# A change to a kernel

A Trainium2 kernel in raw Bass. Each change is traced through the code before it is run; then its result is given, and at the end why.

## The inputs

The reference program's inputs, by name, type and shape:

~~~text
x: float32 [4, 512, 128]
ctx_1024: float32 [4, 154, 128]
mask_BxS2_ff1: float32 [4, 154]
mask_Bx1xSxS2_ff0: float32 [4, 1, 512, 154]
L0_xattn_wq: float32 [128, 128]
L0_xattn_wk: float32 [128, 128]
L0_xattn_wv: float32 [128, 128]
L0_xattn_wo: float32 [128, 128]
L0_xattn_bo: float32 [128]
L0_xattn_ln_gamma: float32 [128]
L0_xattn_ln_beta: float32 [128]
L1_xattn_sa_wq: float32 [128, 128]
L1_xattn_sa_bq: float32 [128]
L1_xattn_sa_wk: float32 [128, 128]
L1_xattn_sa_bk: float32 [128]
L1_xattn_sa_wv: float32 [128, 128]
L1_xattn_sa_bv: float32 [128]
L1_xattn_sa_wo: float32 [128, 128]
L1_xattn_sa_bo: float32 [128]
L1_xattn_ca_wq: float32 [128, 128]
L1_xattn_ca_bq: float32 [128]
L1_xattn_ca_wk: float32 [128, 128]
L1_xattn_ca_bk: float32 [128]
L1_xattn_ca_wv: float32 [128, 128]
L1_xattn_ca_bv: float32 [128]
L1_xattn_ca_wo: float32 [128, 128]
L1_xattn_ca_bo: float32 [128]
L1_xattn_ln1_g: float32 [128]
L1_xattn_ln1_b: float32 [128]
L1_xattn_ln2_g: float32 [128]
L1_xattn_ln2_b: float32 [128]
L1_xattn_ln3_g: float32 [128]
L1_xattn_ln3_b: float32 [128]
L1_xattn_router_w: float32 [128, 8]
L1_xattn_router_b: float32 [8]
L1_xattn_e_w1: float32 [8, 128, 512]
L1_xattn_e_b1: float32 [8, 512]
L1_xattn_e_w2: float32 [8, 512, 128]
L1_xattn_e_b2: float32 [8, 128]
L2_xattn_ln1_g: float32 [128]
L2_xattn_ln1_b: float32 [128]
L2_xattn_ln2_g: float32 [128]
L2_xattn_ln2_b: float32 [128]
L2_xattn_ln3_g: float32 [128]
L2_xattn_ln3_b: float32 [128]
L2_xattn_a1_wq: float32 [128, 128]
L2_xattn_a1_wk: float32 [128, 128]
L2_xattn_a1_wv: float32 [128, 128]
L2_xattn_a1_wo: float32 [128, 128]
L2_xattn_a1_bo: float32 [128]
L2_xattn_a2_wq: float32 [128, 128]
L2_xattn_a2_wk: float32 [128, 128]
L2_xattn_a2_wv: float32 [128, 128]
L2_xattn_a2_wo: float32 [128, 128]
L2_xattn_a2_bo: float32 [128]
L2_xattn_ff_w1: float32 [128, 1024]
L2_xattn_ff_b1: float32 [1024]
L2_xattn_ff_w2: float32 [512, 128]
L2_xattn_ff_b2: float32 [128]
L2_xattn_d_q1: float32 [1]
L2_xattn_d_k1: float32 [1]
L2_xattn_d_v1: float32 [1]
L2_xattn_d_w1: float32 [1]
L2_xattn_d_q2: float32 [1]
L2_xattn_d_k2: float32 [1]
L2_xattn_d_v2: float32 [1]
L2_xattn_d_w2: float32 [1]
L3_xattn_ln1_w: float32 [128]
L3_xattn_ln2_w: float32 [128]
L3_xattn_Wq: float32 [128, 1024]
L3_xattn_Wk: float32 [128, 256]
L3_xattn_Wv: float32 [128, 256]
L3_xattn_Wo: float32 [1024, 128]
L3_xattn_Wgate: float32 [128, 512]
L3_xattn_Wup: float32 [128, 512]
L3_xattn_Wdown: float32 [512, 128]
~~~

## The kernel

This version passes the check below. Parts that the changes do not touch are left out, as marked.

~~~python
import concourse.bass as bass
import numpy as np
from concourse import mybir
from contextlib import ExitStack
B, TOKENS, CTX, D = 4, 512, 154, 128
P = 128
HEADS, HD = 16, 8
TILES = TOKENS // P
CTX_TAIL = CTX - P
GQ_HEADS, KV_HEADS, GQ_HD = 16, 4, 64
EXPERTS, FF = 8, 512
CH = FF // P
ROUND = 1.5 * 2.0 ** 23
HALF_ROUND = 1024.0
LOWEST = -1.0e30
GROUPS = HEADS // 4
PAIRS = HEADS // 2
SLOTS = 12
CODE_SLOTS = 8
STEPS = 32
QUANT_LAG, GROUPED_LAG = 3, 2
GROUPED = 16
COLS = ["L1_xattn_sa_bq", "L1_xattn_sa_bk", "L1_xattn_ca_bq", "L1_xattn_ca_bk",
        "L0_xattn_ln_gamma", "L0_xattn_ln_beta", "L1_xattn_ln1_g", "L1_xattn_ln1_b", "L1_xattn_ln2_g",
        "L1_xattn_ln2_b", "L2_xattn_ln1_g", "L2_xattn_ln1_b", "L2_xattn_ln2_g", "L2_xattn_ln2_b",
        "L2_xattn_ln3_g", "L2_xattn_ln3_b", "L3_xattn_ln1_w", "L3_xattn_ln2_w"]
ROWS = ["L1_xattn_sa_bv", "L1_xattn_ca_bv",
# ... lines 28 to 30 left out
ATTN_WEIGHTS = [pre + w for pre in ("L0_xattn_", "L1_xattn_sa_", "L1_xattn_ca_", "L2_xattn_a1_", "L2_xattn_a2_")
                for w in ("wq", "wk", "wv", "wo")]
STEPS_SIZES = ["L2_xattn_d_q1", "L2_xattn_d_k1", "L2_xattn_d_v1", "L2_xattn_d_w1",
               "L2_xattn_d_q2", "L2_xattn_d_k2", "L2_xattn_d_v2", "L2_xattn_d_w2"]
Q_TERMS = [0, 0, 1, 0, 2, 1, 1, 2]
K_TERMS = [0, 1, 0, 2, 0, 1, 2, 1]
STACK = len(Q_TERMS) * HD
STAGES = 9
L0, SELF, CROSS, MOE, QSELF, QCROSS, FF0, GQA, FF1 = range(STAGES)
EXACT_UNITS, QUANT_UNITS = range(0, 12), range(16, 24)
def stage(u):
    return u // B
def seq(u):
    return u % B
def is_cross(u):
    return stage(u) in (L0, CROSS, QCROSS)
def is_causal(u):
    return stage(u) == SELF
def exact_steps(u):
    return [(c, n) for c in range(PAIRS) for n in range(2 if is_cross(u) else TILES)]
def exact_batches(u):
    out = []
    for g in range(GROUPS):
        if is_cross(u):
            out.append((g, [[(j, 0, 0, 0)] for j in range(4)] + [[(None, 1, 0, 0)]]))
        else:
            out.append((g, [[(j, 0, 0, 0)] for j in range(4)]))
            out.append((g, [[(j, 1, P, 0), (j, 3, 3 * P, 3 * P)] for j in range(4)]))
            out.append((g, [[(j, 2, 2 * P, 0), (j + 1, 2, 2 * P, 2 * P)] for j in (0, 2)]))
    return out
STEP_BASE, BLOCKS, BATCHES, BATCH_BASE, FIRST_SLOT = {}, [], [], {}, {}
# ... lines 62 to 70 left out
EXACT_STEPS = steps_so_far
EXACT_SLOTS = len(BLOCKS)
PER = {u: (5 if is_cross(u) else 10) for u in EXACT_UNITS}
PER_GROUP = {u: len(exact_steps(u)) // GROUPS for u in EXACT_UNITS}
def next_group(u, g):
    return (u, g + 1) if g + 1 < GROUPS else (u + 1, 0) if u + 1 in EXACT_UNITS else None
def steps_in_slot(w):
    u, g = BLOCKS[w][:2]
    n = (w - FIRST_SLOT[u]) % PER[u]
    to = next_group(u, g)
    if to is None:
        return []
    v, h = to
    a, b = (min(PER_GROUP[v], PER_GROUP[v] * m // (PER[u] - 3)) for m in (n, n + 1))
    return [(v, h * PER_GROUP[v] + i) for i in range(a, b)]
def weigh_in_slot(w):
    if w >= 2 and (w - 1 == EXACT_SLOTS or w - 1 < EXACT_SLOTS and BLOCKS[w - 2][2] != BLOCKS[w - 1][2]):
        return BLOCKS[w - 2][2]
    return None
QUANT_BASE, QUANT_STEPS = {}, []
# ... lines 91 to 94 left out
QUANT_LAST = {QUANT_BASE[u + 1] + QUANT_LAG + 1: u for u in QUANT_UNITS}
def quant_step(n):
    u, n = QUANT_STEPS[n]
    return (u, n // 4, n % 2, 2 * (n // 2 % 2), 2) if is_cross(u) else (u, n // 8, n % 2, n // 2 % 4, 1)
def at(table, slot, *items):
    table.setdefault(slot, []).extend(items)
def schedule():
    exact, moe, quant, ff0, gqa, ff1 = {}, {}, {}, {}, {}, {}
    before = [("ctx", 0), ("x", 0), ("pads", 0), ("K", 0), ("Q", 0), ("kt", 0)]
    for u in EXACT_UNITS:
        f, per, nxt = FIRST_SLOT[u], PER[u], u + 1
# ... lines 106 to 157 left out
    for u in QUANT_UNITS:
        f, per = QUANT_BASE[u], QUANT_BASE[u + 1] - QUANT_BASE[u]
        if u == 16:
            for slot, name in ((0, "M4a"), (2, "M4b"), (4, "M5a"), (6, "M5b"), (8, "H")):
                at(quant, f + slot, (name, u - 1))
        else:
            for slot, name in zip((5, 6, 8) if per == 16 else (6, 8, 10), "WMH"):
                at(quant, f + slot, (name, u - 1))
        if u + 1 in QUANT_UNITS:
            for slot, name in zip((9, 11, 12) if per == 16 else (14, 18, 22), "QKV"):
                at(quant, f + slot, (name, u + 1))
    for slot, *items in ((0, ("W", 23), ("zg", 24)), (1, ("gK", 28, 0)), (2, ("M", 23)), (3, ("gK", 28, 1)), (4, ("H", 23)),
# ... lines 170 to 172 left out
        at(ff0, slot, *items)
    def queries(v, first, places):
        for n, place in enumerate(places):
            yield place, "gqb" if n % 2 else "gqa", v, first + n // 2
# ... lines 177 to 205 left out
SCHEDULE = schedule()
BEFORE, EXACT_ITEMS, MOE_ITEMS, QUANT_ITEMS, FF0_ITEMS, GQA_ITEMS, FF1_ITEMS, AFTER = SCHEDULE
THROUGH_MISC = {"ctx": 1, "x": 1, "K": 1, "Q": 1, "V": 1, "tops": 1, "N1": 1, "N2": 1,
                "W": 1, "H": 1, "cnc": 1, "R1": 1, "C": 1, "B": 1, "gK": 1, "gV": 1, "gqa": 1, "gqb": 1, "gt": 1, "Wt": 1}
def count_items():
    misc, m = {}, 0
    for table in SCHEDULE:
        for slot in sorted(table):
            for item in table[slot]:
                misc[item] = m
                m += THROUGH_MISC.get(item[0], 0)
        if table is BEFORE:
            misc[("tops", 0, 0)] = m
            m += 1
    return misc
MISC = count_items()
def out_of(*item):
    return MISC[item] + THROUGH_MISC[item[0]]
def norm_index(u, second=False):
    return u if u < 12 else 12 + 2 * (u - 12) + second if u < 16 else u + 4
HT_SCALE = ["L0_xattn_ln_gamma", "L1_xattn_ln1_g", "L1_xattn_ln2_g", "L2_xattn_ln1_g",
            "L2_xattn_ln2_g", "L2_xattn_ln3_g", "L3_xattn_ln1_w", "L3_xattn_ln2_w"]
HT_BIAS = ["L0_xattn_ln_beta", "L1_xattn_ln1_b", "L1_xattn_ln2_b", "L2_xattn_ln1_b",
           "L2_xattn_ln2_b", "L2_xattn_ln3_b"]
POST_NORMS = ["L0_xattn_ln_gamma", "L1_xattn_ln1_g", "L1_xattn_ln2_g", "L1_xattn_ln3_g"]
POST_BIAS = ["L0_xattn_ln_beta", "L1_xattn_ln1_b", "L1_xattn_ln2_b", "L1_xattn_ln3_b"]
NEXT_BIAS = ["L1_xattn_sa_bo", "L1_xattn_ca_bo", None, "L2_xattn_a1_bo", "L2_xattn_a2_bo", "L2_xattn_ff_b2"]
def build(nc, io, out):
    fp32, bf16, fp16, u32 = mybir.dt.float32, mybir.dt.bfloat16, mybir.dt.float16, mybir.dt.uint32
    ALU, ACT, AX = mybir.AluOpType, mybir.ActivationFunctionType, mybir.AxisListType
    ctx = ExitStack()
    with ctx:
        def sb(name, shape, dt=fp32):
            return ctx.enter_context(nc.sbuf_tensor(name, shape, dt))
        def sem(name):
            return ctx.enter_context(nc.semaphore(name))
        ident = sb("ident", [P, P])
        ident_half = sb("ident_half", [P, P], fp16)
        ident_bf = sb("ident_bf", [P, P], bf16)
        causalT = sb("causalT", [P, P], bf16)
        causal = sb("causal", [P, P], bf16)
# ... lines 247 to 297 left out
        arena = sb("arena", [P, 28992])
        def place(area, at):
            def put(shape, dt=fp32):
                size = int(np.prod(shape[1:])) * (4 if dt in (fp32, u32) else 2)
                size4 = (size + 3) // 4
                flat = area[:, at[0] // 4:at[0] // 4 + size4]
                at[0] += 4 * size4
                if dt != fp32:
                    flat = flat.bitcast(dt)
                flat = flat[:, 0:int(np.prod(shape[1:]))]
                names = "abcdef"[:len(shape) - 1]
                if len(shape) == 2:
                    return flat
                sizes_of = {n: z for n, z in zip(names[1:], shape[2:])}
                return flat.rearrange("p (" + " ".join(names) + ") -> p " + " ".join(names), **sizes_of)
            return put
        put = place(late, [0])
        k_half = put([P, 2, 2, PAIRS, TOKENS], bf16)
        put = place(late, [0])
        e_w1, e_w2 = put([P, EXPERTS, FF]), put([P, EXPERTS, CH, D])
        put = place(late, [0])
# ... lines 319 to 323 left out
        put = place(arena, [0])
# ... lines 325 to 343 left out
        put = place(arena, [0])
        e_h = put([P, 2, CH, TOKENS])
        quant_at = [16384]
        put = place(arena, quant_at)
        qT_codes, k4_codes = put([P, 2, TOKENS], bf16), put([P, 2, 4, TOKENS], bf16)
        v_quant, v_quant_tail = put([P, 2, TILES, HEADS, 32], bf16), put([P, 2, HEADS, 32], bf16)
        probs, codes = put([P, 2, 2, TOKENS]), put([P, 2, 2, TOKENS], fp16)
        pT_codes = put([P, CODE_SLOTS, TILES, 2 * P], bf16)
        q_round, k_round, v_round = put([P, TOKENS]), put([P, TOKENS]), put([P, TILES, D])
        ff_at = quant_at[0]
        put = place(arena, [ff_at])
        ff_h, ff_g = put([P, 2, CH, TOKENS]), put([P, 2, TOKENS])
        put = place(arena, [0])
        gq_oT = put([P, GQ_HEADS // 2, TOKENS])
        gq_qT, gq_kT = put([P, 2, GQ_HEADS // 2, TOKENS]), put([P, 2, KV_HEADS, CTX])
        gq_v, turn, k_turn = put([P, 2, 2, KV_HEADS * GQ_HD]), put([P, 2, TOKENS]), put([P, 2, CTX])
        gq_p = put([P, 2, 4, P])
        gqa_at = [ff_at]
        put = place(arena, gqa_at)
        gq_pT, gq_pT_tail = put([P, 2, 4, TOKENS]), put([P, 2, TOKENS])
        gq_exp_p, shifted, mask_add = put([P, 3, 4, CTX]), put([P, 3, 4, CTX]), put([P, 2, TILES, CTX])
        gq_p_tail = put([P, 2, TILES, 4, 32])
        score = [ctx.enter_context(nc.psum_tensor(f"score{i}", [P, 2, 512], fp32)) for i in range(2)]
        trans = [ctx.enter_context(nc.psum_tensor(f"trans{i}", [P, 512], fp32)) for i in range(2)]
        acc = ctx.enter_context(nc.psum_tensor("acc", [P, 512], fp32))
        misc = ctx.enter_context(nc.psum_tensor("misc", [P, 512], fp32))
        misc_t = misc[:, :].rearrange("p (t d) -> p t d", t=TILES)
        up_bank = [score[0][:, 0, :], score[0][:, 1, :], score[1][:, 0, :], score[1][:, 1, :]]
        scratch = {side: nc.dram_tensor(f"{side}_terms", [2 * HD, 3, PAIRS, TOKENS], bf16)
                   for side in "qk"}
        k_terms_ctx = nc.dram_tensor("k_terms_ctx", [2 * HD, 3, PAIRS, P + 32], bf16)
# ... lines 375 to 426 left out
        quant_top = sem("quant_top")
        quant_top_scaled = sem("quant_top_scaled")
        quant_exp = sem("quant_exp")
        quant_inv = sem("quant_inv")
        codes_ready = sem("codes_ready")
        codes_raised = sem("codes_raised")
        codes_copied = sem("codes_copied")
        pair_weighed = sem("pair_weighed")
        gate_raised = sem("gate_raised")
# ... lines 436 to 446 left out
        gq_inv = sem("gq_inv")
        gq_p_ready = sem("gq_p_ready")
        gq_p_raised = sem("gq_p_raised")
# ... lines 450 to 452 left out
        def whole(t):
            return t[tuple(slice(None) for _ in t.shape)]
        def col(name):
            n = COLS.index(name)
            return cols[:, n:n + 1]
        def row_all(name):
            return rows[:, ROWS.index(name):ROWS.index(name) + 1, :].to_broadcast([P, TILES, D])
        def w_of(u, n):
            at = 4 * (stage(u) if stage(u) < MOE else stage(u) - 1) + n
            return attn_w[:, at, :]
# ... lines 463 to 466 left out
        SEQUENCE_LOADS = 9
        with nc.Block() as once:
# ... lines 469 to 477 left out
            def _(sp):
                for dst, src in loads:
                    sp.dma_start(dst, src).then_inc(weights_in, 16)
# ... lines 481 to 498 left out
            @once.gpsimd
            def _(pool):
                nc.gpsimd.memset(ctx_in, 0.0)
                nc.gpsimd.memset(pad_col, 1.0).then_inc(ctx_in_cleared, 1)
# ... lines 503 to 512 left out
                nc.gpsimd.memset(ones_tail, 0.0).then_inc(cleared, 1)
                pool.wait_ge(cleared, 3)
                wide = v_cols.rearrange("p t (a i j) c -> p (t a) i j c", i=2, j=4)
                for i in range(2):
                    nc.gpsimd.memset(wide[:, :, i, :, 16 + HD * i:16 + HD * (i + 1)], 1.0)
            @once.vector
            def _(dve):
# ... lines 520 to 528 left out
                    for i in range(2):
                        at_col = i * (P + HD) + 32 * j + 16
                        nc.vector.memset(v_tail[rows_j, :, at_col:at_col + HD], 1.0)
                nc.vector.tensor_copy(ident_half[:, :], ident[:, :])
                nc.vector.tensor_copy(ident_bf[:, :], ident[:, :])
                nc.vector.tensor_copy(causal[:, :], causal_f)
                nc.vector.tensor_copy(causalT[:, :], causalT_f)
# ... lines 536 to 546 left out
        with nc.Block() as block:
            @block.sync
            def _(sp):
                for dst, src in [(e_b2[:, :], io["L1_xattn_e_b2"]), (ff_w1[:, :], io["L2_xattn_ff_w1"]),
                                 (ff_w2[:, :, :], io["L2_xattn_ff_w2"].rearrange("(c p) d -> p c d", p=P))]:
                    sp.dma_start(dst, src).then_inc(ff_in, 16)
                for u in EXACT_UNITS:
                    width = P + 32 if is_cross(u) else TOKENS
                    keys = (k_half_ctx if is_cross(u) else k_half)[:, u % 2, :, :, :]
                    for side, terms, done, stacked in (("k", K_TERMS, k_out, k_stacked), ("q", Q_TERMS, q_out, q_stacked)):
                        wide = width if side == "k" else TOKENS
                        terms_of = (k_terms_ctx if side == "k" and is_cross(u) else scratch[side]).ap()
                        sp.wait_ge(parts_ready, 2 * u + (1 if side == "k" else 2))
                        if u:
                            sp.wait_ge(stacked, 16 * 2 * len(terms) * u)
                        for t in range(3):
                            sp.dma_start(terms_of[:, t, :, :].rearrange("r c k -> c r k"), parts[side][:, t, 0:wide])                                .then_inc(done, 16)
                        sp.wait_ge(done, 48 * (u + 1))
                        if u >= 2:
                            sp.wait_ge(scoresT_ready, FIRST_SLOT[u - 1])
                        if u == SELF * B and side == "k":
                            sp.wait_ge(k_half_cleared, 1)
                        for s in range(2):
                            for n, term in enumerate(terms):
                                r = slice(s * STACK + n * HD, s * STACK + (n + 1) * HD)
                                dst = keys[r, s, :, :] if side == "k" else q_stack[r, u % 2, :, :]
                                sp.dma_start(dst, terms_of[s * HD:(s + 1) * HD, term, :, :]).then_inc(stacked, 16)
                    if u == 9:
                        sp.dma_start(e_w1, io["L1_xattn_e_w1"].rearrange("e d f -> d e f")).then_inc(expert_in, 16)
                        sp.dma_start(e_w2, io["L1_xattn_e_w2"].rearrange("e (c p) d -> p e c d", p=P))\
                            .then_inc(expert_in, 16)
                sp.wait_ge(down_raised, EXPERTS * B)
                for dst, src in [(rope, io["rope"]), (gq_wk, io["wk"]), (gq_wk_rot, io["wk_rot"]),
                                 (gq_wv, io["L3_xattn_Wv"]), (gq_wq, io["L3_xattn_Wq"]), (gq_wq_rot, io["wq_rot"]),
                                 (gq_wo, io["L3_xattn_Wo"].rearrange("(c p) d -> p c d", p=P)),
                                 (w_gate, io["L3_xattn_Wgate"]), (w_up, io["L3_xattn_Wup"]),
                                 (w_down, io["L3_xattn_Wdown"].rearrange("(c p) d -> p c d", p=P))]:
                    sp.dma_start(dst, src).then_inc(gqa_in, 16)
                for b in range(B):
                    if b >= 2:
                        sp.wait_ge(gq_top, GROUPED * (b - 1))
                    sp.dma_start(mask_add[:, b % 2, :, :],
                                 mask_dram[slice(b, b + 1), :, :, :].rearrange("a p t k -> p (a t) k"))\
                        .then_inc(mask_in[b], 16)
                for b in range(B):
                    sp.wait_ge(ff_added, B + b + 1)
                    sp.dma_start(out_dram[slice(b, b + 1), :, :, :].rearrange("a p t d -> p (a t) d"),
                                 y[:, (FF1 * B + b) % 2, :, :]).then_inc(out_written[b], 16)
                for b in range(B):
                    sp.wait_ge(out_written[b], 16)
            @block.tensor
            def _(pe):
                def to_misc(m):
                    if m:
                        pe.wait_ge(misc_read, m)
                def raise_context(src):
                    nc.tensor.transpose(misc[:, 0:P], src[:, 0, :], ident[:, :])
                    return nc.tensor.transpose(misc[:, P:CTX], src[0:CTX_TAIL, 1, :], ident[0:CTX_TAIL, 0:CTX_TAIL])
                def raise_tiles(src):
                    for t in range(TILES):
                        ins = nc.tensor.transpose(misc[:, t * P:(t + 1) * P], src[:, t, :], ident[:, :])
                    return ins
                def wait_features(u):
                    pe.wait_ge(misc_read, out_of("x", u) if stage(u) == L0 else out_of("H", u - B))
                def item(name, u, n=None):
# ... lines 612 to 625 left out
                    elif name == "K":
                        if is_cross(u):
                            pe.wait_ge(misc_read, out_of("ctx", b))
                            ins = nc.tensor.matmul(misc[:, 0:CTX], w_of(u, 1), ctxT[:, b, :], start=True, stop=True)
                        else:
# ... lines 631 to 817 left out
                def up(n):
                    e, c = n // CH % EXPERTS, n % CH
                    if n >= 4:
                        pe.wait_ge(up_done, n - 3)
                    b = n // CH // EXPERTS
                    if e == 0:
                        pe.wait_ge(misc_read, out_of("H", 8 + b))
                    nc.tensor.matmul(up_bank[n % 4], e_w1[:, e, c * P:(c + 1) * P], hT[:, b, :], start=True, stop=True)\
                        .then_inc(up_raised, 1)
                def down(n, half):
                    e = n % EXPERTS
                    if half == 0:
                        pe.wait_ge(up_done, (n + 1) * CH)
                        if n >= 2:
                            pe.wait_ge(down_added, n - 1)
                    for t in (2 * half, 2 * half + 1):
                        for c in range(CH):
                            ins = nc.tensor.matmul(trans[n % 2][:, t * D:(t + 1) * D], e_h[:, n % 2, c, t * P:(t + 1) * P],
                                                   e_w2[:, e, c, :], start=(c == 0), stop=(c == CH - 1))
                    if half:
                        ins.then_inc(down_raised, 1)
# ... lines 839 to 851 left out
                def scores_quant(i):
                    u, t, a, h, heads = quant_step(i)
                    n = CTX if is_cross(u) else TOKENS
                    if i == QUANT_BASE[u]:
                        pe.wait_ge(q_coded, u - 15)
                        pe.wait_ge(k_coded, u - 15)
                    if i >= 2:
                        pe.wait_ge(quant_exp, i - 1)
                    for z in range(heads):
                        for j in range(2):
                            r = 32 * (2 * a + j)
                            ins = nc.tensor.matmul(score[i % 2][:, j, z * n:(z + 1) * n],
                                                   qT_codes[r:r + 32, u % 2, t * P:(t + 1) * P],
                                                   k4_codes[r:r + 32, u % 2, h + z, 0:n], start=True, stop=True)
                    ins.then_inc(quant_scored, 1)
                def raise_codes(i):
                    u, t, a, h, heads = quant_step(i)
                    pe.wait_ge(codes_ready, i + 1)
                    if i >= 2:
                        pe.wait_ge(codes_copied, i - 1)
                    for k in range(TILES):
                        first = k % 2 * CTX + k // 2 * P if is_cross(u) else k * P
                        for j in range(2):
                            of = slice((2 * k + j) * P, (2 * k + j + 1) * P)
                            ins = nc.tensor.transpose(trans[i % 2][:, :].bitcast(fp16)[:, of],
                                                      codes[:, i % 2, j, first:first + P], ident_half[:, :])
                    ins.then_inc(codes_raised, 1)
                def weigh_pair(n):
                    u, t, _, first, heads = quant_step(2 * n)
                    pe.wait_ge(codes_copied, 2 * n + 2)
                    if 2 * n == QUANT_BASE[u]:
                        pe.wait_ge(v_coded, u - 15)
                        if u > 16:
                            pe.wait_ge(oT_ready, u - 16)
                    tiles = 2 if is_cross(u) else TILES
                    for z in range(heads):
                        i = first + z
                        for k in range(tiles):
                            vals = v_quant_tail[:, u % 2, :, :] if is_cross(u) and k else v_quant[:, u % 2, k, :, :]
                            for j in range(4):
                                ins = nc.tensor.matmul(acc[32 * j:32 * j + 32, P * t:P * (t + 1)], vals[:, 4 * j + i, :],
                                                       pT_codes[:, (2 * n + j // 2) % CODE_SLOTS, heads * k + z,
                                                                j % 2 * P:(j % 2 + 1) * P],
                                                       start=(i == 0 and k == 0), stop=(i == 3 and k == tiles - 1))
                    ins.then_inc(pair_weighed, 1)
                pe.wait_ge(up_done, EXPERTS * B * CH)
                pe.wait_ge(down_added, EXPERTS * B)
                for i in range(len(QUANT_STEPS) + QUANT_LAG + 1):
                    if i < len(QUANT_STEPS):
                        scores_quant(i)
                    if 0 <= i - QUANT_LAG < len(QUANT_STEPS):
                        raise_codes(i - QUANT_LAG)
                    if i > QUANT_LAG and (i - QUANT_LAG) % 2 == 0:
                        weigh_pair((i - QUANT_LAG) // 2 - 1)
                    for it in QUANT_ITEMS.get(i, ()):
                        item(*it)
                def feed_forward(first, items, w_g, w_u, w_d):
                    def downs(k):
                        n = k + first // CH
                        pe.wait_ge(ff_h_ready, (n + 1) * CH)
                        if n % B >= 2:
                            pe.wait_ge(ff_added, n - 1)
                        for t in range(TILES):
                            for c in range(CH):
                                ins = nc.tensor.matmul(trans[n % 2][:, t * D:(t + 1) * D],
                                                       ff_h[:, n % 2, c, t * P:(t + 1) * P], w_d[:, c, :],
                                                       start=(c == 0), stop=(c == CH - 1))
                        ins.then_inc(ff_down_raised, 1)
                    for s in range(B * CH):
                        n, k, c = first + s, s // CH, s % CH
                        if c == 0:
                            pe.wait_ge(misc_read, out_of("H", (20 if first == 0 else 28) + k))
                        if s >= 2:
                            pe.wait_ge(gate_ready, n - 1)
# ... lines 926 to 934 left out
                    downs(B - 1)
                pe.wait_ge(codes_copied, len(QUANT_STEPS))
                pe.wait_ge(quant_exp, len(QUANT_STEPS))
                feed_forward(0, FF0_ITEMS, ff_w1[:, FF:], ff_w1[:, 0:FF], ff_w2)
                def scores_grouped(i):
# ... lines 940 to 952 left out
                def raise_probs(v):
                    pe.wait_ge(gq_p_ready, v + 1)
                    if v >= 2:
                        pe.wait_ge(gq_copied["act" if v % 2 else "dve"], v // 2)
                    for h in range(4):
                        ins = nc.tensor.transpose(trans[v % 2][:, h * P:(h + 1) * P], gq_p[:, v % 2, h, :], ident[:, :])
                    ins.then_inc(gq_p_raised, 1)
# ... lines 960 to 1001 left out
            def _(act):
                def tail_four(src, done):
                    nc.scalar.copy(ctxT_tail4[:, :, 0:CTX_TAIL],
                                   src.unsqueeze(1).to_broadcast([P, 4, CTX_TAIL])).then_inc(tail4_ready, 1)
# ... lines 1006 to 1073 left out
                def copy_acc(u, half):
                    act.wait_ge(weighed, BATCH_BASE[u] + (2 if is_cross(u) else 6) * (half + 1))
                    if half == 0 and u:
                        act.wait_ge(misc_raised, out_of("N2", u - 1))
                    nc.scalar.copy(acc_sb[half], acc[:, :]).then_inc(acc_copied, 1)
# ... lines 1079 to 1099 left out
                def expert(n):
                    act.wait_ge(up_raised, n + 1)
                    e = n // CH
                    if e >= 2:
                        act.wait_ge(down_raised, e - 1)
                    nc.scalar.activation(e_h[:, e % 2, n % CH, :], up_bank[n % 4], ACT.Gelu,
                                         bias=b1_cols[:, n % (EXPERTS * CH):n % (EXPERTS * CH) + 1]).then_inc(up_done, 1)
# ... lines 1107 to 1115 left out
                def of_step(z, i):
                    u, t, a, h, heads = quant_step(i)
                    z = z[:, :].rearrange("p (t x j i) -> p t x j i", x=2, j=2, i=4)[:, t, a, :, h:h + heads]
                    return z if heads > 1 else z.rearrange("p j i -> p (j i)")
                for i in range(len(QUANT_STEPS)):
# ... lines 1121 to 1124 left out
                    nc.scalar.activation(of_step(minus_top, i), of_step(top_score, i), ACT.Copy,
                                         scale=exp_scale[:, of:of + 1]).then_inc(quant_top_scaled, 1)
                    if i >= 2:
                        act.wait_ge(codes_ready, i - 1)
                    act.wait_ge(quant_top_scaled, i + 1)
                    for j in range(2):
                        for z in range(heads):
                            at_col = t * HEADS + 4 * (2 * a + j) + h + z
                            of = slice(z * width, (z + 1) * width)
                            ins = nc.scalar.activation(probs[:, i % 2, j, of], score[i % 2][:, j, of], ACT.Exp,
                                                       bias=minus_top[:, at_col:at_col + 1],
                                                       scale=exp_scale[:, stage(u) - QSELF:stage(u) - QSELF + 1],
                                                       accum_out=total[:, at_col:at_col + 1])
                    ins.then_inc(quant_exp, 1)
                    for it in QUANT_ITEMS.get(i, ()):
                        item(*it)
                def gates(first, items, func):
                    for s in range(B * CH):
                        n, c = first + s, s % CH
                        act.wait_ge(gate_raised, n + 1)
                        if n >= 2:
                            act.wait_ge(ff_h_ready, n - 1)
                        bias = ffb_cols[:, CH + c:CH + c + 1] if first == 0 else 0.0
                        nc.scalar.activation(ff_g[:, n % 2, :], score[0][:, n % 2, :], func, bias=bias)\
                            .then_inc(gate_ready, 1)
                        for it in items.get(s, ()):
                            item(*it)
                gates(0, FF0_ITEMS, ACT.Gelu)
                def copy_probs(v):
                    act.wait_ge(gq_p_raised, v + 1)
                    g, t = v // TILES, v % TILES
                    if g >= 2:
                        act.wait_ge(gq_weighed, 2 * g - 2)
                    nc.scalar.copy(gq_pT[:, g % 2, :, t * P:(t + 1) * P],
                                   trans[v % 2][:, :].rearrange("p (h q) -> p h q", h=4)).then_inc(gq_copied["act"], 1)
                for i in range(GROUPED * B + 8):
                    if i < GROUPED * B:
# ... lines 1162 to 1187 left out
            def _(dve):
                order = [0]
                def then(ins):
                    order[0] += 1
                    ins.then_inc(dve_order, 1)
                    dve.wait_ge(dve_order, order[0])
# ... lines 1194 to 1222 left out
                def split(side, width):
                    src, p3 = {"q": q_full, "k": k_full}[side], parts[side]
                    then(nc.vector.tensor_tensor(src[:, 0:width], src[:, 0:width], p3[:, 0, 0:width], ALU.subtract))
                    then(nc.vector.tensor_copy(p3[:, 1, 0:width], src[:, 0:width]))
                    nc.vector.tensor_tensor(p3[:, 2, 0:width], src[:, 0:width], p3[:, 1, 0:width], ALU.subtract)\
                        .then_inc(parts_ready, 1)
                def spread_values(u, dst, src, i, j=None):
                    r = slice(src.start_partition(), src.start_partition() + src.shape[0])
                    def heads(z):
                        z = z.rearrange("p (a i j d) -> p a i j d", a=2, i=2, j=4)
                        return z[:, :, i, :, :] if j is None else z[:, :, :, j, :]
                    if stage(u) == L0:
                        return nc.vector.tensor_copy(dst, heads(src))
                    name = ("L1_xattn_sa_bv", "L1_xattn_ca_bv")[stage(u) - 1]
                    return nc.vector.tensor_tensor(dst, heads(src), heads(rows[r, ROWS.index(name), :]), ALU.add)
                def rounded(dst, src, size, rows_n=P):
                    then(nc.vector.tensor_scalar(dst, src, inv_sizes[0:rows_n, size:size + 1], ROUND, ALU.mult, ALU.add))
                    then(nc.vector.tensor_scalar(dst, dst, ROUND - 128.0, ROUND + 127.0, ALU.max, ALU.min))
# ... lines 1241 to 1449 left out
                def top_exact(u, i):
                    c, n = exact_steps(u)[i]
                    at_step = STEP_BASE[u] + i
                    dve.wait_ge(scores_ready, at_step + 1)
                    tops = minus_top[:, :].rearrange("p (t h) -> p h t", h=HEADS)[:, 2 * c:2 * c + 2, :]
                    if is_cross(u):
                        dst = tops[:, :, 2 * n:2 * n + 2]
                        src = score[at_step % 2][:, :, 0:2 * CTX].rearrange("p s (j k) -> p s j k", j=2)
                    else:
                        dst, src = tops[:, :, n], score[at_step % 2][:, :, 0:P * (n + 1)]
                    nc.vector.tensor_reduce(dst, src, axis=AX.X, op=ALU.max, negate=True).then_inc(top_ready, 1)
                def split_tops(u, g):
                    tops = minus_top[:, :].rearrange("p (t h) -> p t h", h=HEADS)[:, :, 4 * g:4 * g + 4]
                    to = top_cols[:, g % 2, :, :, :]
                    dve.wait_ge(top_ready, STEP_BASE[u] + PER_GROUP[u] * (g + 1))
                    if GROUPS * u + g >= 2:
                        two_before = GROUPS * u + g - 2
                        dve.wait_ge(misc_raised, out_of("tops", two_before // GROUPS, two_before % GROUPS))
                    then(nc.vector.tensor_copy(to[:, :, :, 0], tops))
                    then(nc.vector.tensor_tensor(top_left, tops, to[:, :, :, 0], ALU.subtract))
                    then(nc.vector.tensor_copy(to[:, :, :, 1], top_left))
                    nc.vector.tensor_tensor(to[:, :, :, 2], top_left, to[:, :, :, 1], ALU.subtract).then_inc(top_split, 1)
                for it in BEFORE[0]:
                    item(*it)
# ... lines 1474 to 1498 left out
                def of_step(z, i):
                    u, t, a, h, heads = quant_step(i)
                    z = z[:, :].rearrange("p (t x j i) -> p t x j i", x=2, j=2, i=4)[:, t, a, :, h:h + heads]
                    return z if heads > 1 else z.rearrange("p j i -> p (j i)")
                def copy_codes(i):
                    dve.wait_ge(codes_raised, i + 1)
                    if i >= CODE_SLOTS:
                        dve.wait_ge(pair_weighed, (i - CODE_SLOTS) // 2 + 1)
                    nc.vector.tensor_scalar(pT_codes[:, i % CODE_SLOTS, :, :].rearrange("p k q -> p (k q)"),
                                            trans[i % 2][:, :].bitcast(fp16)[:, 0:2 * P * TILES],
                                            -HALF_ROUND, 255.0, ALU.add, ALU.min).then_inc(codes_copied, 1)
                quant_steps = len(QUANT_STEPS)
                for i in range(quant_steps + QUANT_LAG + 2):
                    if i < quant_steps:
                        src = score[i % 2][:, :, :]
                        if is_cross(QUANT_STEPS[i][0]):
                            src = src[:, :, 0:2 * CTX].rearrange("p j (z k) -> p j z k", z=2)
                        dve.wait_ge(quant_scored, i + 1)
                        nc.vector.tensor_reduce(of_step(top_score, i), src, axis=AX.X, op=ALU.max,
                                                negate=True).then_inc(quant_top, 1)
                    if 1 <= i < quant_steps + 1:
                        t, v_ = of_step(total, i - 1), of_step(inv_total, i - 1)
                        dve.wait_ge(quant_exp, i)
                        if is_cross(QUANT_STEPS[i - 1][0]):
                            then(nc.vector.tensor_scalar(t, t, sizes[:, 7:8], None, ALU.mult))
# ... lines 1524 to 1526 left out
                    if i in QUANT_LAST:
                        u = QUANT_LAST[i]
                        dve.wait_ge(pair_weighed, QUANT_BASE[u + 1] // 2)
                        of = stage(u) - QSELF
                        nc.vector.tensor_scalar(oT[:, :], acc[:, :], out_scale[:, of:of + 1], None, ALU.mult)\
                            .then_inc(oT_ready, 1)
                    for it in QUANT_ITEMS.get(i, ()):
                        item(*it)
                def feed_forward(first, items):
                    for s in range(B * CH):
                        n, c = first + s, s % CH
# ... lines 1538 to 1553 left out
                def copy_probs(v):
                    dve.wait_ge(gq_p_raised, v + 1)
                    g, t = v // TILES, v % TILES
                    if g >= 2:
                        dve.wait_ge(gq_weighed, 2 * g - 2)
                    nc.vector.tensor_copy(gq_pT[:, g % 2, :, t * P:(t + 1) * P],
                                          trans[v % 2][:, :].rearrange("p (h q) -> p h q", h=4))\
                        .then_inc(gq_copied["dve"], 1)
# ... lines 1562 to 1595 left out
            def _(pool):
                order = [0]
                def then(ins):
                    order[0] += 1
                    ins.then_inc(pool_order, 1)
                    pool.wait_ge(pool_order, order[0])
                def deviations(n):
                    pool.wait_ge(stats_ready, n + 1)
                    nc.gpsimd.tensor_tensor(rstd[:, :], spread[:, :], minus_half[:, :], ALU.pow).then_inc(rstd_ready, 1)
                def based(u, name):
                    return nc.gpsimd.tensor_tensor(x[:, seq(u), :, :], x[:, seq(u), :, :], row_all(name), ALU.add)
                def item(name, u, n=None):
# ... lines 1608 to 1649 left out
                    elif name in ("M", "M4b") and u < 16:
# ... lines 1651 to 1653 left out
                        based(u, POST_BIAS[stage(u)]).then_inc(x_ready, 1)
                        pool.wait_ge(x_ready, k + 1)
                    elif name in ("M", "M5b") and u < 24:
                        k = norm_index(u, True)
                        pool.wait_ge(normed_ready, TILES * (k + 1))
                        based(u, NEXT_BIAS[stage(u)]).then_inc(x_ready, 1)
                        pool.wait_ge(x_ready, k + 1)
                    elif name == "cna":
                        pool.wait_ge(ctx_stats_ready, b + 1)
                        nc.gpsimd.tensor_tensor(ctx_rstd[:, :], ctx_spread[:, :], minus_half[:, 0:2], ALU.pow)\
                            .then_inc(ctx_rstd_ready, 1)
                    elif name == "zv":
                        pool.wait_ge(misc_raised, out_of("W", 11))
                        nc.gpsimd.memset(v_quant.rearrange("p a t h c -> p (a t h c)").bitcast(fp32), 0.0)
                        nc.gpsimd.memset(v_quant_tail.rearrange("p a h c -> p (a h c)").bitcast(fp32), 0.0)\
                            .then_inc(v_quant_cleared, 1)
                        pool.wait_ge(v_quant_cleared, 1)
                    elif name == "zg":
                        pool.wait_ge(misc_raised, out_of("W", 23))
                        nc.gpsimd.memset(gq_p_tail, 0.0).then_inc(gq_p_cleared, 1)
                        pool.wait_ge(gq_p_cleared, 1)
                    elif name == "gqb":
                        pool.wait_ge(misc_read, out_of("gqb", u, n))
                        nc.gpsimd.tensor_tensor(gq_qT[:, b % 2, n, :], gq_qT[:, b % 2, n, :], turn[:, n % 2, :], ALU.add)\
                            .then_inc(gq_q_ready, 1)
# ... lines 1679 to 1682 left out
                def of_step(z, i):
                    u, t, a, h, heads = quant_step(i)
                    z = z[:, :].rearrange("p (t x j i) -> p t x j i", x=2, j=2, i=4)[:, t, a, :, h:h + heads]
                    return z if heads > 1 else z.rearrange("p j i -> p (j i)")
                quant_steps = len(QUANT_STEPS)
                for i in range(quant_steps + 1):
                    if i:
                        u, t, a, h, heads = quant_step(i - 1)
                        width = CTX if is_cross(u) else TOKENS
                        pool.wait_ge(quant_inv, i)
                        if not is_cross(u):
                            then(nc.gpsimd.tensor_scalar(of_step(inv_total, i - 1), of_step(inv_total, i - 1),
                                                         inv_sizes[:, 3:4], None, ALU.mult))
                        if i >= 3:
                            pool.wait_ge(codes_raised, i - 2)
                        for j in range(2):
                            for z in range(heads):
                                at_col = t * HEADS + 4 * (2 * a + j) + h + z
                                of = slice(z * width, (z + 1) * width)
                                ins = nc.gpsimd.tensor_scalar(codes[:, (i - 1) % 2, j, of], probs[:, (i - 1) % 2, j, of],
                                                              inv_total[:, at_col:at_col + 1], HALF_ROUND, ALU.mult, ALU.add)
                        ins.then_inc(codes_ready, 1)
                    for it in QUANT_ITEMS.get(i, ()):
                        item(*it)
# ... lines 1707 to 1709 left out
                for i in range(GROUPED * B + 8):
                    if 1 <= i < GROUPED * B + 1:
                        v = i - 1
                        g, t = v % GROUPED // TILES, v % TILES
                        pool.wait_ge(gq_inv, i)
                        if v >= 2:
                            pool.wait_ge(gq_p_raised, v - 1)
                        if t == 0 and v >= 2 * TILES:
                            before = v // TILES - 2
                            pool.wait_ge(misc_raised, out_of("gt", 28 + before // GROUPS, before % GROUPS))
                        at_col = t * HEADS + 4 * g
                        inv = inv_total[:, at_col:at_col + 4].unsqueeze(2)
# ... lines 1722 to 1731 left out
def constants():
# ... lines 1733 to 1747 left out
    c["expert_no"] = np.tile(np.arange(EXPERTS, dtype=np.float32), (P, 1))
# ... lines 1749 to 1751 left out
    angle = np.tile(angle, (1, P // half)).T
# ... lines 1753 to 1755 left out
def turned(w):
    return np.ascontiguousarray(w.reshape(D, -1, 2, GQ_HD // 2)[:, :, ::-1, :].reshape(D, -1))
def twice(w):
    return np.ascontiguousarray(np.tile(w.reshape(D, KV_HEADS, 1, GQ_HD), (1, 1, 2, 1)).reshape(D, KV_HEADS, 2 * GQ_HD))
def kernel(**inputs):
# ... lines 1761 to 1775 left out
    io = {n: nc.dram_tensor("in_" + n, z.shape, mybir.dt.from_np(z.dtype), kind="ExternalInput").ap()
          for n, z in arrays.items()}
    out = nc.dram_tensor("out", (B, TOKENS, D), mybir.dt.float32, kind="ExternalOutput").ap()
# ... lines 1779 to 1781 left out
~~~

## The check

Each version is built for the chip and then run in the instruction-level simulator with its race detector on. The run must end, and the outputs must be finite and agree with the reference within bounds. A version can fail by a data race, a semaphore race, a deadlock, NaN or inf, wrong values, a read of memory that it has not written, or a refusal by the build. The simulator fills memory that was never written with NaN and refuses most reads of bytes that still belong to an earlier tile.

## Change 1, to the kernel above

~~~diff
--- before.py
+++ after.py
@@ -18,7 +18,8 @@
 SLOTS = 12
 CODE_SLOTS = 8
 STEPS = 32
-QUANT_LAG, GROUPED_LAG = 3, 2
+CODE_SOURCES = 4
+QUANT_LAG, GROUPED_LAG = 5, 2
 GROUPED = 16
 COLS = ["L1_xattn_sa_bq", "L1_xattn_sa_bk", "L1_xattn_ca_bq", "L1_xattn_ca_bk",
         "L0_xattn_ln_gamma", "L0_xattn_ln_beta", "L1_xattn_ln1_g", "L1_xattn_ln1_b", "L1_xattn_ln2_g",
@@ -161,7 +162,7 @@
             for slot, name in ((0, "M4a"), (2, "M4b"), (4, "M5a"), (6, "M5b"), (8, "H")):
                 at(quant, f + slot, (name, u - 1))
         else:
-            for slot, name in zip((5, 6, 8) if per == 16 else (6, 8, 10), "WMH"):
+            for slot, name in zip((7, 8, 10) if per == 16 else (7, 9, 11), "WMH"):
                 at(quant, f + slot, (name, u - 1))
         if u + 1 in QUANT_UNITS:
             for slot, name in zip((9, 11, 12) if per == 16 else (14, 18, 22), "QKV"):
@@ -240,7 +241,6 @@
         def sem(name):
             return ctx.enter_context(nc.semaphore(name))
         ident = sb("ident", [P, P])
-        ident_half = sb("ident_half", [P, P], fp16)
         ident_bf = sb("ident_bf", [P, P], bf16)
         causalT = sb("causalT", [P, P], bf16)
         causal = sb("causal", [P, P], bf16)
@@ -347,26 +347,35 @@
         put = place(arena, quant_at)
         qT_codes, k4_codes = put([P, 2, TOKENS], bf16), put([P, 2, 4, TOKENS], bf16)
         v_quant, v_quant_tail = put([P, 2, TILES, HEADS, 32], bf16), put([P, 2, HEADS, 32], bf16)
-        probs, codes = put([P, 2, 2, TOKENS]), put([P, 2, 2, TOKENS], fp16)
-        pT_codes = put([P, CODE_SLOTS, TILES, 2 * P], bf16)
+        probs = put([P, 2, 2, TOKENS])
+        pT_at = quant_at[0]
+        pT_codes = put([P, CODE_SLOTS, 2 * TILES, P], bf16)
+        put = place(arena, [pT_at])
+        pT_raised = put([P, CODE_SLOTS, 2 * TILES, P], fp16)
+        put = place(arena, [0])
+        codes = put([P, CODE_SOURCES, 2, TOKENS], fp16)
+        put = place(arena, quant_at)
         q_round, k_round, v_round = put([P, TOKENS]), put([P, TOKENS]), put([P, TILES, D])
-        ff_at = quant_at[0]
-        put = place(arena, [ff_at])
-        ff_h, ff_g = put([P, 2, CH, TOKENS]), put([P, 2, TOKENS])
-        put = place(arena, [0])
+        gq_at = [0]
+        put = place(arena, gq_at)
         gq_oT = put([P, GQ_HEADS // 2, TOKENS])
         gq_qT, gq_kT = put([P, 2, GQ_HEADS // 2, TOKENS]), put([P, 2, KV_HEADS, CTX])
         gq_v, turn, k_turn = put([P, 2, 2, KV_HEADS * GQ_HD]), put([P, 2, TOKENS]), put([P, 2, CTX])
         gq_p = put([P, 2, 4, P])
+        ff_at = max(quant_at[0], gq_at[0])
+        put = place(arena, [ff_at])
+        ff_h, ff_g = put([P, 2, CH, TOKENS]), put([P, 2, TOKENS])
         gqa_at = [ff_at]
         put = place(arena, gqa_at)
         gq_pT, gq_pT_tail = put([P, 2, 4, TOKENS]), put([P, 2, TOKENS])
         gq_exp_p, shifted, mask_add = put([P, 3, 4, CTX]), put([P, 3, 4, CTX]), put([P, 2, TILES, CTX])
         gq_p_tail = put([P, 2, TILES, 4, 32])
         score = [ctx.enter_context(nc.psum_tensor(f"score{i}", [P, 2, 512], fp32)) for i in range(2)]
-        trans = [ctx.enter_context(nc.psum_tensor(f"trans{i}", [P, 512], fp32)) for i in range(2)]
+        trans_pair = ctx.enter_context(nc.psum_tensor("trans", [P, 2, 512], fp32))
+        trans = [trans_pair[:, i, :] for i in range(2)]
         acc = ctx.enter_context(nc.psum_tensor("acc", [P, 512], fp32))
         misc = ctx.enter_context(nc.psum_tensor("misc", [P, 512], fp32))
+        quant_score = score + [trans_pair]
         misc_t = misc[:, :].rearrange("p (t d) -> p t d", t=TILES)
         up_bank = [score[0][:, 0, :], score[0][:, 1, :], score[1][:, 0, :], score[1][:, 1, :]]
         scratch = {side: nc.dram_tensor(f"{side}_terms", [2 * HD, 3, PAIRS, TOKENS], bf16)
@@ -427,9 +436,9 @@
         quant_top = sem("quant_top")
         quant_top_scaled = sem("quant_top_scaled")
         quant_exp = sem("quant_exp")
+        codes_turned = [sem(f"codes_turned{i}") for i in range(CODE_SLOTS)]
         quant_inv = sem("quant_inv")
         codes_ready = sem("codes_ready")
-        codes_raised = sem("codes_raised")
         codes_copied = sem("codes_copied")
         pair_weighed = sem("pair_weighed")
         gate_raised = sem("gate_raised")
@@ -529,7 +538,6 @@
                     for i in range(2):
                         at_col = i * (P + HD) + 32 * j + 16
                         nc.vector.memset(v_tail[rows_j, :, at_col:at_col + HD], 1.0)
-                nc.vector.tensor_copy(ident_half[:, :], ident[:, :])
                 nc.vector.tensor_copy(ident_bf[:, :], ident[:, :])
                 nc.vector.tensor_copy(causal[:, :], causal_f)
                 nc.vector.tensor_copy(causalT[:, :], causalT_f)
@@ -583,6 +591,14 @@
                                  (w_down, io["L3_xattn_Wdown"].rearrange("(c p) d -> p c d", p=P))]:
                     sp.dma_start(dst, src).then_inc(gqa_in, 16)
                 for b in range(B):
+                    if b == 2:
+                        for i in range(len(QUANT_STEPS)):
+                            sp.wait_ge(codes_ready, i + 1)
+                            if i >= CODE_SLOTS:
+                                sp.wait_ge(pair_weighed, (i - CODE_SLOTS) // 2 + 1)
+                            sp.dma_start_transpose(pT_raised[:, i % CODE_SLOTS, :, :],
+                                                   codes[:, i % CODE_SOURCES, :, :].rearrange("p j k -> p (j k)"))\
+                                .then_inc(codes_turned[i % CODE_SLOTS], 16)
                     if b >= 2:
                         sp.wait_ge(gq_top, GROUPED * (b - 1))
                     sp.dma_start(mask_add[:, b % 2, :, :],
@@ -855,27 +871,15 @@
                     if i == QUANT_BASE[u]:
                         pe.wait_ge(q_coded, u - 15)
                         pe.wait_ge(k_coded, u - 15)
-                    if i >= 2:
-                        pe.wait_ge(quant_exp, i - 1)
+                    if i >= 3:
+                        pe.wait_ge(quant_exp, i - 2)
                     for z in range(heads):
                         for j in range(2):
                             r = 32 * (2 * a + j)
-                            ins = nc.tensor.matmul(score[i % 2][:, j, z * n:(z + 1) * n],
+                            ins = nc.tensor.matmul(quant_score[i % 3][:, j, z * n:(z + 1) * n],
                                                    qT_codes[r:r + 32, u % 2, t * P:(t + 1) * P],
                                                    k4_codes[r:r + 32, u % 2, h + z, 0:n], start=True, stop=True)
                     ins.then_inc(quant_scored, 1)
-                def raise_codes(i):
-                    u, t, a, h, heads = quant_step(i)
-                    pe.wait_ge(codes_ready, i + 1)
-                    if i >= 2:
-                        pe.wait_ge(codes_copied, i - 1)
-                    for k in range(TILES):
-                        first = k % 2 * CTX + k // 2 * P if is_cross(u) else k * P
-                        for j in range(2):
-                            of = slice((2 * k + j) * P, (2 * k + j + 1) * P)
-                            ins = nc.tensor.transpose(trans[i % 2][:, :].bitcast(fp16)[:, of],
-                                                      codes[:, i % 2, j, first:first + P], ident_half[:, :])
-                    ins.then_inc(codes_raised, 1)
                 def weigh_pair(n):
                     u, t, _, first, heads = quant_step(2 * n)
                     pe.wait_ge(codes_copied, 2 * n + 2)
@@ -890,8 +894,7 @@
                             vals = v_quant_tail[:, u % 2, :, :] if is_cross(u) and k else v_quant[:, u % 2, k, :, :]
                             for j in range(4):
                                 ins = nc.tensor.matmul(acc[32 * j:32 * j + 32, P * t:P * (t + 1)], vals[:, 4 * j + i, :],
-                                                       pT_codes[:, (2 * n + j // 2) % CODE_SLOTS, heads * k + z,
-                                                                j % 2 * P:(j % 2 + 1) * P],
+                                                       pT_codes[:, (2 * n + j // 2) % CODE_SLOTS, j % 2 * TILES + tiles * z + k, :],
                                                        start=(i == 0 and k == 0), stop=(i == 3 and k == tiles - 1))
                     ins.then_inc(pair_weighed, 1)
                 pe.wait_ge(up_done, EXPERTS * B * CH)
@@ -899,8 +902,6 @@
                 for i in range(len(QUANT_STEPS) + QUANT_LAG + 1):
                     if i < len(QUANT_STEPS):
                         scores_quant(i)
-                    if 0 <= i - QUANT_LAG < len(QUANT_STEPS):
-                        raise_codes(i - QUANT_LAG)
                     if i > QUANT_LAG and (i - QUANT_LAG) % 2 == 0:
                         weigh_pair((i - QUANT_LAG) // 2 - 1)
                     for it in QUANT_ITEMS.get(i, ()):
@@ -1131,7 +1132,7 @@
                         for z in range(heads):
                             at_col = t * HEADS + 4 * (2 * a + j) + h + z
                             of = slice(z * width, (z + 1) * width)
-                            ins = nc.scalar.activation(probs[:, i % 2, j, of], score[i % 2][:, j, of], ACT.Exp,
+                            ins = nc.scalar.activation(probs[:, i % 2, j, of], quant_score[i % 3][:, j, of], ACT.Exp,
                                                        bias=minus_top[:, at_col:at_col + 1],
                                                        scale=exp_scale[:, stage(u) - QSELF:stage(u) - QSELF + 1],
                                                        accum_out=total[:, at_col:at_col + 1])
@@ -1501,16 +1502,15 @@
                     z = z[:, :].rearrange("p (t x j i) -> p t x j i", x=2, j=2, i=4)[:, t, a, :, h:h + heads]
                     return z if heads > 1 else z.rearrange("p j i -> p (j i)")
                 def copy_codes(i):
-                    dve.wait_ge(codes_raised, i + 1)
-                    if i >= CODE_SLOTS:
-                        dve.wait_ge(pair_weighed, (i - CODE_SLOTS) // 2 + 1)
-                    nc.vector.tensor_scalar(pT_codes[:, i % CODE_SLOTS, :, :].rearrange("p k q -> p (k q)"),
-                                            trans[i % 2][:, :].bitcast(fp16)[:, 0:2 * P * TILES],
+                    of = i % CODE_SLOTS
+                    dve.wait_ge(codes_turned[of], 16 * (i // CODE_SLOTS + 1))
+                    nc.vector.tensor_scalar(pT_codes[:, of, :, :].rearrange("p k q -> p (k q)"),
+                                            pT_raised[:, of, :, :].rearrange("p k q -> p (k q)"),
                                             -HALF_ROUND, 255.0, ALU.add, ALU.min).then_inc(codes_copied, 1)
                 quant_steps = len(QUANT_STEPS)
                 for i in range(quant_steps + QUANT_LAG + 2):
                     if i < quant_steps:
-                        src = score[i % 2][:, :, :]
+                        src = quant_score[i % 3][:, :, :]
                         if is_cross(QUANT_STEPS[i][0]):
                             src = src[:, :, 0:2 * CTX].rearrange("p j (z k) -> p j z k", z=2)
                         dve.wait_ge(quant_scored, i + 1)
@@ -1693,13 +1693,15 @@
                         if not is_cross(u):
                             then(nc.gpsimd.tensor_scalar(of_step(inv_total, i - 1), of_step(inv_total, i - 1),
                                                          inv_sizes[:, 3:4], None, ALU.mult))
-                        if i >= 3:
-                            pool.wait_ge(codes_raised, i - 2)
+                        if i - 1 >= CODE_SOURCES:
+                            turned = i - 1 - CODE_SOURCES
+                            pool.wait_ge(codes_turned[turned % CODE_SLOTS], 16 * (turned // CODE_SLOTS + 1))
                         for j in range(2):
                             for z in range(heads):
                                 at_col = t * HEADS + 4 * (2 * a + j) + h + z
                                 of = slice(z * width, (z + 1) * width)
-                                ins = nc.gpsimd.tensor_scalar(codes[:, (i - 1) % 2, j, of], probs[:, (i - 1) % 2, j, of],
+                                to = slice(z * 2 * P, z * 2 * P + width)
+                                ins = nc.gpsimd.tensor_scalar(codes[:, (i - 1) % CODE_SOURCES, j, to], probs[:, (i - 1) % 2, j, of],
                                                               inv_total[:, at_col:at_col + 1], HALF_ROUND, ALU.mult, ALU.add)
                         ins.then_inc(codes_ready, 1)
                     for it in QUANT_ITEMS.get(i, ()):
~~~

### Trace

**Step 1, the diff hunk by hunk.**
- Constants: CODE_SOURCES = 4, QUANT_LAG 3 → 5.
- schedule: W/M/H of the previous quant unit move to slots 7,8,10 (16-step units) or 7,9,11 (32-step units).
- ident_half and its copy are removed.
- Arena: `codes` moves to offset 0 with four slots. `pT_raised` (fp16) aliases `pT_codes` (bf16), now [P,8,8,P]. `ff_at` becomes a max.
- PSUM: the trans banks become one tensor `trans_pair`, which is also the third quant score buffer.
- Semaphores: eight `codes_turned`; `codes_raised` is gone.
- SP: 192 DMA transposes sit ahead of the third mask load.
- PE: three-deep score rotation, raise_codes gone, new pT index. ACT and DVE use `quant_score[i % 3]`.
- copy_codes reads SBUF. Pool waits on `codes_turned` and writes at `z * 2 * P`.

**Step 2, arena in bytes.** quant_at starts at 16384. The codes operands take 2048+8192+8192+2048, reaching 36864; probs reaches 45056, pT_codes 61440, and the three round buffers 67584. The gq group sums to 16384+32768+4928+4096+4096+1232+4096 = 67600. So ff_at = 67600, 16 bytes past quant_at. The gqa group adds 44288, ending at 111888, below 28992·4 = 115968. `put = place(arena, quant_at)` resumes after pT_codes because quant_at was advanced; the alias used its own list. The space fits.

**Step 3, who else owns bytes 0..8191?** e_h lies there, read by the expert down matmuls. Pool's first codes write waits on quant_inv, which follows quant_exp, then quant_scored, and PE issues its first score after `pe.wait_ge(down_added, EXPERTS * B)`. Those reads are complete. Later gq_oT covers the bytes, in the GQA phase. PE enters feed_forward only after `pe.wait_ge(codes_copied, len(QUANT_STEPS))`, which implies every transpose landed. mask_add now lies at 102864..107791, clear of ff_h/ff_g (end 88080) and of the quant area; its first loads still wait on down_raised 32. Exact-phase placements are left out and are not guessed at.

**Step 4, PSUM.** Score buffers 2+2 banks, trans_pair 2, acc 1, misc 1: eight banks. Each matmul stays in one bank, since j selects it and width is 512, or 154 starting at z·154. Does step 2 overwrite trans while experts are still being added? It has no quant_exp wait, but down_added 32 comes before the loop. Step 3 reuses score[0] and waits quant_exp ≥ 1, so ACT has read step 0. ACT's exp needs minus_top of that step, which comes from DVE's reduce (the exact wait is among unseen lines, unchanged), so DVE is finished as well. Step 191 uses trans_pair (191 % 3 = 2), and feed_forward waits quant_exp 192 before its down matmuls touch trans. Bank conflicts are closed.

**Step 5, the transpose operands.** The source is [128, 1024] fp16 in SBUF, the destination [128, 8, 128] fp16 in SBUF, issued from SP. The Trainium skill (DMA: Bandwidth & Descriptors) requires HWDGE, an SBUF destination, a 2-byte dtype, partitions in multiples of 16 and 32-byte alignment. Slot offsets 45056+2048·s and 2048·s are multiples of 32; the base address of arena is not shown. Only SP transposes in the printed lines, so the two-stream corruption does not arise. The builder's exact shape rule for a three-dimensional output is unseen; the natural result is out[q, k, p] = in[p, 128k + q].

**Step 6, does the index match?** Self: block j·4+k, and the reader uses `j % 2 * TILES + tiles * z + k` with z = 0. Equal. Cross: pool writes head z at 256z in half j, so key tile k is block 4j+2z+k; tiles = 2 gives the same. The slot (2n + j//2) % 8 selects the a-step as before. Values remain 1024+code, shifted by −1024 and capped at 255.

**Step 7, are unwritten columns read?** In cross units columns 154..255 of each half are not written by pool. The first 128 steps are self units writing all 512 columns in all four sources, so the bytes are finite old codes. They fall on value rows 26..127 of v_quant_tail, which "zv" memsets to 0; the V item that fills it is left out but unchanged. The old blocks also took unused columns there. No NaN arises.

**Step 8, source and destination reuse.** Pool step 4 waits codes_turned[0] ≥ 16, so the DMA of step 0 has finished reading; step 12 waits codes_turned[0] ≥ 32 for DMA 8. DMA 8 writes slot 0 after `pair_weighed` ≥ 1, which implies codes_copied ≥ 2, so both DVE's in-place work and PE's reads are done. DMA 191 waits pair_weighed 92, covering step 183. Each slot semaphore has one DMA in flight, because DVE consumed value 16 before DMA 8 could issue; pool's wait for 16 precedes codes_ready 9. Full multiples of 16 are awaited, so no partial count is mistaken for completion.

**Step 9, the in-place DVE operation.** Input and output have the same start, pattern and width; fp16 becomes bf16. The skill's overlap warning (VectorE: DVE Perf Modes) concerns partial overlap across port halves. Here each element overwrites only itself, so even a two-port split is safe.

**Step 10, can the ring stall?** The DVE lines calling copy_codes are left out; taking lag i−5 or i−6, both work. PE iteration 7 weighs pair 0, needing codes_copied 2: DVE iteration 6 or 7, whose reduce needs only score 7, already issued. ACT step i needs codes_ready i−1, hence pool step i−2, hence DMA i−6, hence pair (i−14)//2, weighed around PE iteration i−7. Middle trip i = 100: DMA 94 needs pair_weighed 44, meaning pair 43, weighed at PE iteration 93. Last: PE i = 197 weighs pair 95. SP meets the transposes before any gq_top wait, and only the third and fourth masks wait behind them.

**Step 11, moved items.** The last pair of a unit is weighed at PE f+5, DVE fills oT at f+6 (QUANT_LAST), and W now sits at 7. The first pair of the next unit comes at f+7, after oT_ready. With 16-step units, order becomes W, M, Q, H, K, V; Q(u+1) and H(u−1) use different sequences of hT, and MISC is counted from the same table on every engine. Item bodies are left out, so a shared scratch between M and H cannot be excluded, though the printed lines suggest none. V at 12 still follows the last weighing of the other parity.

**Step 12, names.** Pool's local `turned` shadows the weight helper only inside that function, where the helper is not called. The visible uses of ident_half and codes_raised are all removed. trans[i] as a slice still accepts [:, a:b].

**Step 13, weighing.** No fault is found. The riskiest access is the DMA write into pT_raised over codes PE may still read; it is closed by `sp.wait_ge(pair_weighed, (i - CODE_SLOTS) // 2 + 1)`. What doubt remains lies in the builder's rule for the transpose shape and in unseen item lines. The forecast is a pass.

Verdict before the run: it passes the check (chance of passing: 79 in 100).

### Result

The version passed the check. It also gave the right result on a Trainium2 chip.

## Why change 1 passed

A near version failed with a data race:

~~~text
RaceCondition: Single-core race (core 0)
WRITE(arena) without proper synchronization with prior op WRITE(arena) which is DVE instruction #2246, but this WRITE is only synchronized with DVE instructions through #2245.
Prior Instruction I-18712 : DVE TensorCopy wait:S[gq_p_raised]>=1 out=[dt.float32@arena_set+16896:[[28992, 128], [512, 4], [1, 128]]] in=[dt.float32@trans_set:[[1024, 128], [1, 512]]]  update:S[gq_copied_dve]++1
Current Instruction I-21390 :  PL TensorTensor wait:S[gq_inv]>=2 out=[dt.float32@arena_set+16388:[[28992, 128], [1, 512]]] in=[dt.float32@arena_set+22632:[[28992, 128], [154, 4], [1, 128]], dt.float32@inv_total_set+16:[[64, 128], [1, 4], [0, 128]]] op=AluOpType.mult 
~~~

From that version to this one:

~~~diff
--- before.py
+++ after.py
@@ -357,12 +357,13 @@
         put = place(arena, quant_at)
         q_round, k_round, v_round = put([P, TOKENS]), put([P, TOKENS]), put([P, TILES, D])
-        ff_at = quant_at[0]
-        put = place(arena, [ff_at])
-        ff_h, ff_g = put([P, 2, CH, TOKENS]), put([P, 2, TOKENS])
-        put = place(arena, [0])
+        gq_at = [0]
+        put = place(arena, gq_at)
         gq_oT = put([P, GQ_HEADS // 2, TOKENS])
         gq_qT, gq_kT = put([P, 2, GQ_HEADS // 2, TOKENS]), put([P, 2, KV_HEADS, CTX])
         gq_v, turn, k_turn = put([P, 2, 2, KV_HEADS * GQ_HD]), put([P, 2, TOKENS]), put([P, 2, CTX])
         gq_p = put([P, 2, 4, P])
+        ff_at = max(quant_at[0], gq_at[0])
+        put = place(arena, [ff_at])
+        ff_h, ff_g = put([P, 2, CH, TOKENS]), put([P, 2, TOKENS])
         gqa_at = [ff_at]
         put = place(arena, gqa_at)
~~~

The easiest break was the packing of `arena`. Moving `codes` to offset 0 removes 4096 bytes from the quant group: its end falls from 71680 in the passing kernel to 67584. The gq group ends at 67600, so the old `ff_at = quant_at[0]` no longer clears it, though it did before by 4080 bytes.

The near version kept that line. `gq_p` starts at byte 63504, and its second half is elements 16388 to 16899, the message's Pool output. `gq_pT` then started at 67584, element 16896, the message's DVE output. The last four elements (16 bytes) of `gq_p[:, 1]` were the first four of `gq_pT`. Pool at v = 1 waits `gq_inv` ≥ 2 and nothing there orders it after DVE's `copy_probs(0)`: the message says synchronized only through #2245, while the write is #2246.

Here `ff_at = max(quant_at[0], gq_at[0])` gives 67600, element 16900, so the two are disjoint and need no wait. The rule comes from the code and the message: regions live together in one arena must not overlap, or their accesses must be ordered. The transposes also passed in the simulator and gave the right result on the chip.

The trace in hindsight. The forecast was right. Step 2 decided it: 67600 against 67584, which recounts correctly, as do the group sum of 44288 and the end at 111888. It used the numbers to show that the space fits, and never said that the 16 bytes are the tail of `gq_p[:, 1]` under `gq_pT`, so the real risk was closed but not named. Step 13 ranked the `pT_raised` reuse as riskiest instead; its closing line holds. No step that carries the verdict is false. One word of step 10 is too strong: "only the third and fourth masks wait behind them" leaves out the stores to `out_dram`, which also follow the transposes in SP's order, harmlessly, since they wait for `ff_added` of the last stage.

Steps 3, 4, 7, 10 and 11 leaned partly on left-out lines (exact-phase placements, the `quant_top` wait, the copy_codes call, item bodies), and step 5 on an unseen shape rule. The pass settles the builder's acceptance of the transpose and shows no fault in those unseen lines; the chip run supports the transpose layout.

To carry over. When a buffer leaves a hand-packed arena group, recompute the end of every other group that is live beside whatever starts at that group's end. A start taken from one group's cursor may have cleared the other group only by the removed bytes.
